# A change to a kernel

A Trainium2 kernel in Tile. Each change is traced through the code before it is run; then its result is given, and at the end why.

## The inputs

The reference program's inputs, by name, type and shape:

~~~text
L0_attn_resid: float32 [4, 512, 512]
L0_attn_Wq: float32 [512, 512]
L0_attn_Wk: float32 [512, 128]
L0_attn_Wv: float32 [512, 128]
L0_attn_Wo: float32 [512, 512]
L0_ffn_W_gate: float32 [1376, 512]
L0_ffn_W_up: float32 [1376, 512]
L0_ffn_W_down: float32 [512, 1376]
~~~

## The kernel

This version passes the check below.

~~~python
import math
from collections import deque
from contextlib import ExitStack
import numpy as np
import concourse.bass as bass
import concourse.tile as tile
from concourse import mybir
from concourse.bass import ts
from concourse.masks import make_identity
from concourse._compat import with_exitstack
F32 = mybir.dt.float32
AF = mybir.ActivationFunctionType
ALU = mybir.AluOpType
PSUM = bass.MemoryType.PSUM
B, T, D = 4, 512, 512
NH, NKV, DH = 32, 8, 16
FF = 1376
P = 128
NT = T // P
NK = D // P
NF = (FF + P - 1) // P
EPS = 1e-5
MASKED = -1e30
BIG = 3.0e38
HEAD_ROWS = np.array(
    [
        (4 * (4 * t + r) + 2 * u + hf) * DH + d
        for t in range(2)
        for u in range(2)
        for r in range(4)
        for hf in range(2)
        for d in range(DH)
    ]
)
KEY_ROWS = np.array([(4 * t + r) * DH + d for r in range(4) for t in range(2) for d in range(DH)])
ROTATE = [16 * hf + (d + 8) % 16 for hf in range(2) for d in range(DH)]
SWAP = [(d + 16) % 32 for d in range(32)]
GROUPS = [(b, m, hf) for b in range(B) for m in range(4) for hf in range(2)]
def rope_table():
    f = np.float32
    idx = np.arange(0, DH, 2, dtype=f) / f(DH)
    freq = f(1.0 / (2.0 * math.pi)) * np.power(f(500000.0), -idx)
    factor, lo, hi, length = f(32.0), f(1.0), f(4.0), f(1024.0)
    scaled = np.where(freq < lo / length, freq / factor, freq)
    smooth = np.clip((length * freq - lo) / (hi - lo), f(0.0), f(1.0))
    mixed = (f(1.0) - smooth) * (freq / factor) + smooth * freq
    freq = np.where((freq >= lo / length) & (freq <= hi / length), mixed, scaled).astype(f)
    phase = f(2.0 * math.pi) * np.arange(T, dtype=f)[None, :] * freq[:, None]
    cos, sin = np.cos(phase), np.sin(phase)
    row = np.arange(P)
    d = row % DH
    sign = np.where(d < DH // 2, -1.0, 1.0).astype(f)[:, None]
    first = (row % 32 < DH).astype(f)[:, None]
    ones = [(row % 32 == at).astype(f)[:, None] for at in (16, 0)]
    return np.concatenate([cos[d % 8], sin[d % 8] * sign, first, f(1.0) - first, *ones], axis=1).astype(f)
@with_exitstack
def preln_block_kernel(
    ctx: ExitStack,
    tc: tile.TileContext,
    x: bass.AP,
    wq: bass.AP,
    wk: bass.AP,
    wv: bass.AP,
    wo: bass.AP,
    wg: bass.AP,
    wu: bass.AP,
    wd: bass.AP,
    rope: bass.AP,
    out: bass.AP,
):
    nc = tc.nc
    const = ctx.enter_context(tc.tile_pool(name="const", bufs=1))
    work = ctx.enter_context(tc.tile_pool(name="work", bufs=1))
    small = ctx.enter_context(tc.tile_pool(name="small", bufs=4))
    ps_sc = ctx.enter_context(tc.tile_pool(name="ps_sc", bufs=1, space=PSUM))
    ps_av = ctx.enter_context(tc.tile_pool(name="ps_av", bufs=1, space=PSUM))
    ps_mm = ctx.enter_context(tc.tile_pool(name="ps_mm", bufs=3, space=PSUM))
    dram = ctx.enter_context(tc.tile_pool(name="dram", bufs=1, space=bass.MemoryType.DRAM))
    ctx.enter_context(tc.manual_schedule())
    ident = const.tile([P, P], F32, name="ident")
    make_identity(nc, ident)
    neghalf = const.tile([P, 1], F32, name="neghalf")
    nc.gpsimd.memset(neghalf, -0.5)
    mask = const.tile([P, T], F32, name="mask")
    nc.gpsimd.memset(mask, 0.0)
    nc.gpsimd.affine_select(
        out=mask[:, T - P :],
        in_=mask[:, T - P :],
        compare_op=ALU.is_ge,
        fill=MASKED,
        base=0,
        pattern=[[-1, P]],
        channel_multiplier=1,
    )
    shared = const.tile([P, 3, 2, NK, P], F32, name="shared")
    flat = shared.rearrange("p a b k m -> p (a b k m)")
    wq_sb = flat[:, : NK * D].rearrange("p (k m) -> p k m", k=NK)
    wk_sb, wv_sb = shared[:, 2, 0, :, :], shared[:, 2, 1, :, :]
    wo_sb = const.tile([P, NK, D], F32, name="wo_sb")
    wd_sb = const.tile([P, NF, D], F32, name="wd_sb")
    rope_sb = const.tile([P, 2 * T + 4], F32, name="rope_sb")
    cos, sin = rope_sb[:, 0:T], rope_sb[:, T : 2 * T]
    first, second, one16, one0 = (rope_sb[:, 2 * T + n : 2 * T + n + 1] for n in range(4))
    halves = (first, second)
    low = [const.tile([P, NT, P], F32, name=f"low{hf}") for hf in range(2)]
    homes = [const.tile([P, NF, T], F32, name=f"home{n}") for n in range(3)] + [wd_sb]
    spill = dram.tile([P, NF, T], F32, name="spill")
    def values(n):
        return homes[n][:, 8:11, :].rearrange("p a c -> p (a c)").rearrange("p (j g d) -> p j g d", j=NT, g=NKV)
    cx = [const.tile([P, T], F32, name=f"cx{m}") for m in range(4)]
    e0 = const.tile([P, 4, T], F32, name="e0")
    e1 = const.tile([P, 4, T], F32, name="e1")
    e2 = const.tile([P, 4, 2 * P], F32, name="e2")
    xnTs = {"": const.tile([P, NK, T], F32, name="xnT")}
    xnTs[1] = homes[3][:, :NK, :]
    def xnT_of(b):
        return xnTs.get(b, xnTs[""])
    pairs = [ps_sc.tile([P, 2, T], F32, name=f"sc{n}") for n in range(2)]
    sc = [pairs[r // 2][:, r % 2, :] for r in range(4)]
    av = ps_av.tile([P, T], F32, name="av")
    def load_w(t, src):
        nc.sync.dma_start(out=t, in_=src.rearrange("(k p) m -> p k m", p=P))
    full = deque()
    thin = [True]
    def bank():
        while len(full) > 1:
            full.popleft()()
        return ps_mm.tile([P, T], F32, tag="mm", name="mm")
    xr = {}
    def load_xr(b, i):
        t = work.tile([P, D], F32, tag="xr", name="xr", bufs=6)
        nc.sync.dma_start(out=t, in_=x[b, ts(i, P), :])
        xr[b, i] = t
    def statistics(src):
        st = small.tile([P, 6], F32, tag="st", name="st")
        mv = small.tile([P, 2], F32, tag="mv", name="mv")
        rstd = small.tile([P, 1], F32, tag="rstd", name="rstd")
        nc.vector.bn_stats(st, src)
        nc.vector.bn_aggr(mv, st)
        nc.vector.tensor_scalar(rstd, mv[:, 1:2], EPS, None, ALU.add)
        nc.gpsimd.tensor_tensor(rstd, rstd, neghalf, ALU.pow)
        return src, mv, rstd
    def normalised(dst, found):
        src, mv, rstd = found
        nc.vector.tensor_scalar(dst, src, mv[:, 0:1], rstd, ALU.subtract, ALU.mult)
    aside, later, later_act = deque(), deque(), deque()
    def do(queue, n=1):
        for _ in range(min(n, len(queue))):
            queue.popleft()()
    def transposed(xn, i, xnT):
        pt = bank()
        for k in range(NK):
            nc.tensor.transpose(pt[:, ts(k, P)], xn[:, ts(k, P)], ident)
        src = pt.rearrange("p (k q) -> p k q", k=NK)
        if i % 2 and not thin[0]:
            nc.vector.tensor_copy(xnT[:, :, ts(i, P)], src)
        else:
            nc.scalar.copy(xnT[:, :, ts(i, P)], src)
    def halved(products, finish):
        made = {}
        def one():
            made["ps"] = bank()
            for step in products[: len(products) // 2]:
                step(made["ps"])
        def two():
            for step in products[len(products) // 2 :]:
                step(made["ps"])
            if thin[0]:
                full.append(lambda: finish(made["ps"]))
            else:
                finish(made["ps"])
        return one, two
    def projected(w, m, xnT, finish):
        def product(ps, k):
            nc.tensor.matmul(ps, lhsT=w[:, k, ts(m, P)], rhs=xnT[:, k, :], start=k == 0, stop=k == NK - 1)
        one, two = halved([lambda ps, k=k: product(ps, k) for k in range(NK)], finish)
        return (1.72, one), (1.72, two)
    def rotated(ps, dst, engine=nc.gpsimd):
        rot = work.tile([P, T], F32, tag="rot", name="rot", bufs=4)
        nc.vector.stream_shuffle(rot, ps, ROTATE)
        engine.tensor_tensor(rot, rot, sin, ALU.mult)
        nc.vector.tensor_tensor(dst, ps, cos, ALU.mult)
        engine.tensor_tensor(dst, dst, rot, ALU.add)
    def projections(b, n, early=False):
        home, xa, found, xn = homes[n], {}, {}, {}
        xnT = xnT_of(b)
        def load(i):
            if early:
                xa[i] = xr[b, i]
            else:
                xa[i] = work.tile([P, D], F32, tag="xa", name="xa", bufs=4)
                nc.sync.dma_start(out=xa[i], in_=x[b, ts(i, P), :])
        def norm(i):
            if i < NT:
                found[i] = statistics(xa[i])
            if i > 0:
                xn[i - 1] = work.tile([P, D], F32, tag="xa", name="xa", bufs=4) if early else xa[i - 1]
                normalised(xn[i - 1], found[i - 1])
        def keys():
            def finish(ps):
                kr = work.tile([P, T], F32, tag="rot", name="kr", bufs=4)
                rotated(ps, kr, nc.vector if early else nc.gpsimd)
                def spread():
                    ks = work.tile([P, T], F32, tag="rot", name="ks", bufs=4)
                    nc.vector.stream_shuffle(ks, kr, SWAP)
                    for t, hf, src in ((0, 0, kr), (1, 1, kr), (0, 1, ks), (1, 0, ks)):
                        nc.gpsimd.tensor_scalar(
                            home[:, 4 + 2 * t + hf, :], src, halves[hf], (one16, one0)[hf], ALU.mult, ALU.add
                        )
                if early:
                    spread()
                else:
                    aside.appendleft(spread)
            return projected(wk_sb, 0, xnT, finish)
        def vals():
            def product(ps, i, k):
                nc.tensor.matmul(
                    ps[:, ts(i, P)],
                    lhsT=xnT[:, k, ts(i, P)],
                    rhs=wv_sb[:, k, :],
                    start=k == 0,
                    stop=k == NK - 1,
                )
            def finish(ps):
                nc.scalar.copy(
                    values(n)[:, :, :, DH : 2 * DH].rearrange("p i g d -> p (i g) d"),
                    ps.rearrange("p (a d) -> p a d", d=DH),
                )
            steps = [lambda ps, i=i, k=k: product(ps, i, k) for i in range(NT) for k in range(NK)]
            one, two = halved(steps, finish)
            return (1.8, one), (1.8, two)
        def queries(m):
            engine = nc.vector if early and m == 0 else nc.gpsimd
            return projected(wq_sb, m, xnT, lambda ps: rotated(ps, home[:, m, :], engine))
        def begin():
            for i in range(NT):
                load(i)
            for i in range(NT + 1):
                aside.append(lambda i=i: norm(i))
        def tail(i):
            while i not in xn:
                do(aside)
            transposed(xn[i], i, xnT)
        turned = [(0.45, lambda i=i: tail(i)) for i in range(NT)]
        rest = [*keys(), *queries(0), *vals()]
        for m in range(1, 4):
            rest += queries(m)
        return (0.0, begin), turned, rest
    def attended(b):
        found, xn = {}, {}
        def norm(i):
            if i < NT:
                found[i] = statistics(xr[b, i])
            if i > 0:
                xn[i - 1] = work.tile([P, D], F32, tag="xa", name="xn", bufs=4)
                normalised(xn[i - 1], found[i - 1])
        def outp(i):
            def product(ps, m):
                nc.tensor.matmul(ps, lhsT=cx[m][:, ts(i, P)], rhs=wo_sb[:, m, :], start=m == 0, stop=m == 3)
            def finish(ps):
                nc.vector.tensor_tensor(xr[b, i], ps, xr[b, i], ALU.add)
                aside.append(lambda: norm(i))
                if i == NT - 1:
                    aside.append(lambda: norm(NT))
            one, two = halved([lambda ps, m=m: product(ps, m) for m in range(4)], finish)
            return (1.72, one), (1.72, two)
        def tail(i):
            while i not in xn:
                do(aside)
            transposed(xn[i], i, xnTs[""])
        def begin():
            if (b, 0) not in xr:
                for i in range(NT):
                    load_xr(b, i)
        first = [(0.0, begin), *(step for i in range(NT) for step in outp(i))]
        return first, [(0.45, lambda i=i: tail(i)) for i in range(NT)]
    wgu = {}
    def load_f(c):
        if c >= B * NF or c in wgu:
            return
        f = c % NF
        n = min(P, FF - f * P)
        t = shared[:, c % 3, :, :, :]
        for a, w in enumerate((wg, wu)):
            load_w(t[:, a, :, :n], w[:, f * P : f * P + n])
        wgu[c] = t
    def hidden(b, n):
        gs = {}
        def half(f, a):
            c = b * NF + f
            m = min(P, FF - f * P)
            def product(ps, k):
                if a == 0 and k == 0:
                    load_f(c + 2)
                nc.tensor.matmul(
                    ps[:m, :], lhsT=wgu[c][:, a, k, :m], rhs=xnTs[""][:, k, :], start=k == 0, stop=k == NK - 1
                )
            def finish(ps):
                if a == 0:
                    gs[f] = work.tile([P, T], F32, tag="g", name="g", bufs=2)
                    nc.scalar.activation(gs[f][:m, :], ps[:m, :], AF.Tanh, scale=0.5)
                    nc.vector.scalar_tensor_tensor(gs[f][:m, :], gs[f][:m, :], 1.0, ps[:m, :], ALU.add, ALU.mult)
                else:
                    nc.vector.tensor_tensor(homes[n][:m, f, :], ps[:m, :], gs[f][:m, :], ALU.mult)
            one, two = halved([lambda ps, k=k: product(ps, k) for k in range(NK)], finish)
            return (1.72, one), (1.72, two)
        return [step for f in range(NF) for a in range(2) for step in half(f, a)]
    def down(b, n, tiles=range(NT)):
        py = {}
        def part(i, lo, hi):
            if lo == 0:
                py[i] = bank()
            for f in range(lo, hi):
                m = min(P, FF - f * P)
                nc.tensor.matmul(
                    py[i], lhsT=homes[n][:m, f, ts(i, P)], rhs=wd_sb[:m, f, :], start=f == 0, stop=f == NF - 1
                )
            if hi == NF:
                nc.vector.scalar_tensor_tensor(xr[b, i], py[i], 0.5, xr[b, i], ALU.mult, ALU.add)
                nc.sync.dma_start(out=out[b, ts(i, P), :], in_=xr[b, i])
        for i in tiles:
            for lo, hi in ((0, 2), (2, 4), (4, 6), (6, 8), (8, NF)):
                yield 0.858 * (hi - lo), lambda i=i, lo=lo, hi=hi: part(i, lo, hi)
    qa = {}
    def masked(g):
        if g >= len(GROUPS):
            return
        b, m, hf = GROUPS[g]
        qa[g] = work.tile([P, T], F32, tag="qa", name="qa", bufs=2)
        nc.gpsimd.tensor_scalar(qa[g], homes[HOME[b]][:, m, :], halves[hf], 1.0, ALU.mult, ALU.mult)
    def keys_of(g):
        b, m, hf = GROUPS[g]
        return homes[HOME[b]][:, 4 + 2 * (m // 2) + hf, :]
    def scores(g, at):
        if g >= len(GROUPS):
            return
        k = keys_of(g)
        for i, c in at:
            for r in range(4):
                rows = slice(32 * r, 32 * r + 32)
                n = P * (i + 1)
                nc.tensor.matmul(
                    sc[r][:, c : c + n], lhsT=qa[g][rows, ts(i, P)], rhs=k[rows, :n], start=True, stop=True
                )
    def greatest(g, at, lo, hi):
        if g >= len(GROUPS):
            return
        hf = GROUPS[g][2]
        copy = work.tile([P, 2, T], F32, tag="copy", name="copy", bufs=2)
        nc.scalar.copy(copy[:, :, lo:hi], pairs[1][:, :, lo:hi])
        def maxima(pair, src):
            for i, c in at:
                n = P * (i + 1)
                for r in range(2):
                    junk = work.tile([P, T], F32, tag="junk", name="junk")
                    row = 32 * (2 * pair + r) + 16 * (1 - hf)
                    nc.vector.tensor_tensor_reduce(
                        out=junk[:, :n],
                        in0=src[:, r, c : c + n],
                        in1=mask[:, T - n :],
                        scale=-1.0,
                        scalar=BIG,
                        op0=ALU.add,
                        op1=ALU.min,
                        accum_out=low[hf][:, i, row : row + 1],
                    )
        maxima(0, pairs[0])
        if lo == 0:
            do(full, len(full))
        maxima(1, copy)
        do(full, len(full))
    def lowered(g):
        if g >= len(GROUPS):
            return
        pt = bank()
        for i in range(NT):
            nc.tensor.transpose(pt[:, ts(i, P)], low[GROUPS[g][2]][:, i, :], ident)
        nc.vector.tensor_tensor(qa[g], qa[g], pt, ALU.add)
    def lowered_scores(g, at):
        k = keys_of(g)
        for j, c in at:
            for r in range(4):
                rows = slice(32 * r, 32 * r + 32)
                nc.tensor.matmul(
                    sc[r][:, c : c + T - P * j], lhsT=k[rows, ts(j, P)], rhs=qa[g][rows, P * j :], start=True, stop=True
                )
    def probabilities(at, e, width):
        for n in (1, 0):
            nc.scalar.activation(
                e[:, 2 * n : 2 * n + 2, :], pairs[n][:, :, :width], AF.Exp, scale=1.0 / math.sqrt(DH)
            )
        for j, c in at:
            nc.gpsimd.affine_select(
                out=e[:, :, c : c + P],
                in_=e[:, :, c : c + P],
                compare_op=ALU.is_ge,
                fill=0.0,
                base=0,
                pattern=[[0, 4], [1, P]],
                channel_multiplier=-1,
            )
    us = {}
    def averages(g):
        b, m, hf = GROUPS[g]
        v = values(HOME[b])
        for j, e, c in ((0, e0, 0), (1, e1, 0), (3, e1, 3 * P), (2, e2, 0)):
            n = T - P * j
            for r in range(4):
                nc.tensor.matmul(
                    av[32 * r : 32 * r + 32, P * j :],
                    lhsT=v[:, j, 4 * (m // 2) + r, DH * (1 - hf) : DH * (3 - hf)],
                    rhs=e[:, r, c : c + n],
                    start=j == 0,
                    stop=j == 2,
                )
        def low_half():
            us[m] = work.tile([P, T], F32, tag="us", name="us")
            nc.scalar.mul(cx[m], av, first)
            nc.scalar.mul(us[m], av, second)
        def high_half():
            nc.vector.scalar_tensor_tensor(cx[m], av, second, cx[m], ALU.mult, ALU.add)
            nc.vector.scalar_tensor_tensor(us[m], av, first, us[m], ALU.mult, ALU.add)
        def inverse():
            us[m, "r"] = work.tile([P, T], F32, tag="inv", name="inv")
            nc.vector.stream_shuffle(us[m, "r"], us[m], SWAP)
        def reciprocal(n):
            r = us[m, "r"][:, ts(n, 2 * P)]
            nc.vector.reciprocal(r, r)
            nc.gpsimd.tensor_tensor(cx[m][:, ts(n, 2 * P)], cx[m][:, ts(n, 2 * P)], r, ALU.mult)
        if hf == 0:
            later_act.append(low_half)
        else:
            later.append(lambda: (high_half(), inverse()))
            later.append(lambda: reciprocal(0))
            later.append(lambda: reciprocal(1))
    HOME = {0: 0, 1: 1, 2: 2, 3: 1}
    def load_columns(t, src, lo, hi):
        nc.sync.dma_start(out=t[:, :, lo:hi], in_=src[:, lo:hi].rearrange("(k p) m -> p k m", p=P))
    for i in range(NT):
        load_xr(0, i)
    load_w(wk_sb, wk)
    nc.sync.dma_start(out=rope_sb, in_=rope)
    load_columns(wq_sb, wq, 0, P)
    (begin1, turned1, rest1), (begin2, turned2, rest2), (begin3, turned3, rest3) = (
        projections(b, b) for b in range(1, B)
    )
    begin, turned, start = projections(0, 0, early=True)
    begin[1]()
    do(aside, len(aside))
    begin1[1]()
    load_w(wv_sb, wv)
    load_columns(wq_sb, wq, P, D)
    load_w(wo_sb, wo)
    for t in low:
        nc.gpsimd.memset(t, 0.0)
    nc.gpsimd.memset(values(0), 1.0)
    thin[0] = False
    for cost, step in turned:
        step()
    for cost, step in start[:1]:
        step()
    do(aside, len(aside))
    for n in range(1, 4):
        nc.gpsimd.memset(values(n), 1.0)
    for cost, step in start[1:4]:
        step()
    masked(0)
    for cost, step in start[4:6]:
        step()
    rounds = (((3, 0),), 0, T), (((2, 0), (0, 3 * P)), 0, T), (((1, 2 * P),), 2 * P, T)
    thin[0] = True
    for at, steps in zip(rounds, ([*start[6:8]], [*start[8:10]], [*turned1, *rest1[:2]])):
        scores(0, at[0])
        greatest(0, *at)
        for cost, step in steps:
            step()
    masked(1)
    lowered(0)
    for cost, step in start[10:]:
        step()
    def fill(steps, upto, done):
        while steps and done + steps[0][0] / 2 <= upto:
            cost, step = steps.popleft()
            step()
            done += cost
        return done
    def slot(b, steps):
        steps = deque(steps)
        total = sum(cost for cost, _ in steps)
        shares = [0.17, 0.15, 0.17, 0.17, 0.17, 0.17] if b == 0 else [0.19, 0.17, 0.19, 0.2, 0.25]
        done, part, n = 0.0, 0.0, 0
        thin[0] = b == 0
        def gap():
            nonlocal done, part, n
            part += shares[n % len(shares)]
            n += 1
            done = fill(steps, total * part / 8, done)
        for g in range(8 * b, 8 * b + 8):
            if g % 8 == 7:
                do(aside, len(aside))
            lowered_scores(g, ((0, 0),))
            probabilities(((0, 0),), e0, T)
            do(later)
            if not thin[0]:
                do(aside)
            gap()
            at, lo, hi = rounds[0]
            scores(g + 1, at)
            greatest(g + 1, at, lo, hi)
            do(aside)
            gap()
            lowered_scores(g, ((1, 0), (3, 3 * P)))
            probabilities(((1, 0), (3, 3 * P)), e1, T)
            do(later_act)
            do(later)
            if not thin[0]:
                do(aside)
            gap()
            at, lo, hi = rounds[1]
            scores(g + 1, at)
            greatest(g + 1, at, lo, hi)
            if thin[0]:
                do(aside)
            gap()
            at, lo, hi = rounds[2]
            lowered_scores(g, ((2, 0),))
            scores(g + 1, at)
            greatest(g + 1, at, lo, hi)
            probabilities(((2, 0),), e2, 2 * P)
            masked(g + 2)
            gap()
            if thin[0]:
                averages(g)
                lowered(g + 1)
                do(aside)
                gap()
            else:
                lowered(g + 1)
                averages(g)
        thin[0] = False
        do(full, len(full))
        for cost, step in steps:
            step()
        do(later, len(later))
    def after(step):
        return 0.0, step
    def spilled():
        nc.scalar.dma_start(out=spill, in_=homes[3])
    def load_down():
        whole = FF // P
        load_w(wd_sb[:, :whole, :], wd[: whole * P, :])
        nc.sync.dma_start(out=wd_sb[: FF - whole * P, whole, :], in_=wd[whole * P :, :])
    def restored():
        nc.scalar.dma_start(out=homes[1], in_=spill)
    slot(0, [begin2, *rest1[2:], *turned2, begin3, *rest2, *turned3, *rest3[:-4]])
    before, behind = attended(0)
    tiles = list(down(0, 0))
    cut = len(tiles) // 2
    firsts = after(lambda: (load_f(0), load_f(1)))
    layer = hidden(0, 0)
    slot(
        1,
        [
            *before,
            *rest3[-4:],
            firsts,
            *behind,
            *layer[:4],
            after(spilled),
            *layer[4:20],
            after(load_down),
            *layer[20:],
            *tiles[:cut],
        ],
    )
    before, behind = attended(1)
    tiles, others = list(down(1, 0)), tiles[cut:]
    slot(2, [after(restored), *before, *others, *behind, *hidden(1, 0), *tiles[:cut]])
    before, behind = attended(2)
    tiles, others = list(down(2, 2)), tiles[cut:]
    slot(3, [*before, *others, *behind, *hidden(2, 2), *tiles[:cut]])
    before, behind = attended(3)
    for cost, step in [*before, *tiles[cut:], *behind, *hidden(3, 0), *down(3, 0)]:
        step()
        do(aside)
def kernel(**inputs):
    import concourse.bacc as _bacc
    from concourse.bass_utils import run_bass_kernel_spmd as _run
    a = {name: np.asarray(v) for name, v in inputs.items()}
    arrays = {
        "x": a["L0_attn_resid"],
        "wq": a["L0_attn_Wq"][:, HEAD_ROWS],
        "wk": a["L0_attn_Wk"][:, KEY_ROWS],
        "wv": a["L0_attn_Wv"],
        "wo": a["L0_attn_Wo"][HEAD_ROWS, :],
        "wg": a["L0_ffn_W_gate"].T,
        "wu": a["L0_ffn_W_up"].T,
        "wd": a["L0_ffn_W_down"].T,
        "rope": rope_table(),
    }
    nc = _bacc.Bacc("TRN2", target_bir_lowering=False, num_devices=1)
    sent, args = {}, []
    for name, v in arrays.items():
        v = np.ascontiguousarray(v)
        sent[f"in_{name}"] = v
        args.append(nc.dram_tensor(f"in_{name}", v.shape, mybir.dt.from_np(v.dtype), kind="ExternalInput").ap())
    args.append(nc.dram_tensor("out_0", (B, T, D), F32, kind="ExternalOutput").ap())
    with tile.TileContext(nc) as tc:
        preln_block_kernel(tc, *args)
    r = _run(nc, [sent], core_ids=[0])
    return r.results[0]["out_0"]
~~~

## The check

Each version is built for the chip and then run in the instruction-level simulator with its race detector on. The run must end, and the outputs must be finite and agree with the reference within bounds. A version can fail by a data race, a semaphore race, a deadlock, NaN or inf, wrong values, a read of memory that it has not written, or a refusal by the build. The simulator fills memory that was never written with NaN and refuses most reads of bytes that still belong to an earlier tile. Tile gives a tile its slot at its first write; tiles of one tag take their slots in the order in which the code first writes them, while other ready work may be reordered; a deadlock over slots is found when the kernel is built. The race detector takes semaphore waits and drains, with what follows from them, as order. Queue order serves between TensorE's matmuls and transposes, except in the row-tile case below; on another engine it does not order a compute instruction's write after an earlier compute instruction's read, whatever the distance. It also counts as data races, when nothing orders them, two engines on one PSUM bank and 32-partition quadrant, reads included; two matmuls from different row tiles of one tiling mode into one bank and quadrant; and two Pool instructions in which different Q7 cores both read or both write the same 16 partitions, the cores being counted from each operand's start partition. A wait on an engine's compute instruction covers its earlier compute instructions. Most reads of SBUF or PSUM bytes last written under another tensor's name are refused, padding included.

## Change 1, to the kernel above

~~~diff
--- before.py
+++ after.py
@@ -102,7 +102,8 @@
     cos, sin = rope_sb[:, 0:T], rope_sb[:, T : 2 * T]
     first, second, one16, one0 = (rope_sb[:, 2 * T + n : 2 * T + n + 1] for n in range(4))
     halves = (first, second)
-    low = [const.tile([P, NT, P], F32, name=f"low{hf}") for hf in range(2)]
+    low = [const.tile([P, 32], F32, name=f"low{n}") for n in range(3)]
+    lowest = [dram.tile([P, 32], F32, name=f"lowest{n}") for n in range(2)]
     homes = [const.tile([P, NF, T], F32, name=f"home{n}") for n in range(3)] + [wd_sb]
     spill = dram.tile([P, NF, T], F32, name="spill")
     def values(n):
@@ -116,7 +117,7 @@
     def xnT_of(b):
         return xnTs.get(b, xnTs[""])
     pairs = [ps_sc.tile([P, 2, T], F32, name=f"sc{n}") for n in range(2)]
-    sc = [pairs[r // 2][:, r % 2, :] for r in range(4)]
+    plain, less = pairs
     av = ps_av.tile([P, T], F32, name="av")
     def load_w(t, src):
         nc.sync.dma_start(out=t, in_=src.rearrange("(k p) m -> p k m", p=P))
@@ -326,79 +327,83 @@
         if g >= len(GROUPS):
             return
         b, m, hf = GROUPS[g]
-        qa[g] = work.tile([P, T], F32, tag="qa", name="qa", bufs=2)
+        qa[g] = work.tile([P, T], F32, tag="qa", name="qa", bufs=3)
         nc.gpsimd.tensor_scalar(qa[g], homes[HOME[b]][:, m, :], halves[hf], 1.0, ALU.mult, ALU.mult)
     def keys_of(g):
         b, m, hf = GROUPS[g]
         return homes[HOME[b]][:, 4 + 2 * (m // 2) + hf, :]
-    def scores(g, at):
+    def rows_of(r):
+        return slice(32 * r, 32 * r + 32)
+    def plain_score(g, r, i, dst):
+        k = keys_of(g)[rows_of(r), : P * (i + 1)]
+        nc.tensor.matmul(dst, lhsT=qa[g][rows_of(r), ts(i, P)], rhs=k, start=True, stop=True)
+    def less_score(g, r, j, dst):
+        k = keys_of(g)[rows_of(r), ts(j, P)]
+        nc.tensor.matmul(dst, lhsT=k, rhs=qa[g][rows_of(r), P * j :], start=True, stop=True)
+    def both_scores(h, g, visit):
+        for c, i, j, heads in visit:
+            if h < len(GROUPS):
+                for r in heads:
+                    plain_score(h, r, i, plain[:, r % 2, c : c + P * (i + 1)])
+            for r in (2, 3) if heads[0] == 0 else (0, 1):
+                less_score(g, r, j, less[:, r % 2, c : c + T - P * j])
+    def greatest(g, r, i, src):
+        n = P * (i + 1)
+        junk = work.tile([P, T], F32, tag="junk", name="junk")
+        nc.vector.tensor_tensor_reduce(
+            out=junk[:, :n],
+            in0=src,
+            in1=mask[:, T - n :],
+            scale=-1.0,
+            scalar=BIG,
+            op0=ALU.add,
+            op1=ALU.min,
+            accum_out=low[g % 3][:, NT * r + i : NT * r + i + 1],
+        )
+    def all_greatest(h, visit):
+        if h < len(GROUPS):
+            for c, i, j, heads in visit:
+                for r in heads:
+                    greatest(h, r, i, plain[:, r % 2, c : c + P * (i + 1)])
+        do(full, len(full))
+    def last_visit(h, g):
+        for r in range(4):
+            if h < len(GROUPS):
+                plain_score(h, r, 1, pairs[r // 2][:, r % 2, 2 * P :])
+            less_score(g, r, 2, pairs[r // 2][:, r % 2, : 2 * P])
+        for n in (1, 0):
+            exponentials(e2[:, 2 * n : 2 * n + 2, :], pairs[n][:, :, : 2 * P])
+        causal(e2, 0)
+        masked(g + 3)
+        if h < len(GROUPS):
+            for r in range(4):
+                greatest(h, r, 1, pairs[r // 2][:, r % 2, 2 * P :])
+        do(full, len(full))
+    def turned_round(g):
         if g >= len(GROUPS):
             return
-        k = keys_of(g)
-        for i, c in at:
-            for r in range(4):
-                rows = slice(32 * r, 32 * r + 32)
-                n = P * (i + 1)
-                nc.tensor.matmul(
-                    sc[r][:, c : c + n], lhsT=qa[g][rows, ts(i, P)], rhs=k[rows, :n], start=True, stop=True
-                )
-    def greatest(g, at, lo, hi):
+        t = small.tile([P, 32], F32, tag="turned", name="turned", bufs=2)
+        nc.vector.transpose(t, low[g % 3])
+        nc.sync.dma_start(out=lowest[g % 2], in_=t)
+    def laid_out(g):
         if g >= len(GROUPS):
             return
-        hf = GROUPS[g][2]
-        copy = work.tile([P, 2, T], F32, tag="copy", name="copy", bufs=2)
-        nc.scalar.copy(copy[:, :, lo:hi], pairs[1][:, :, lo:hi])
-        def maxima(pair, src):
-            for i, c in at:
-                n = P * (i + 1)
-                for r in range(2):
-                    junk = work.tile([P, T], F32, tag="junk", name="junk")
-                    row = 32 * (2 * pair + r) + 16 * (1 - hf)
-                    nc.vector.tensor_tensor_reduce(
-                        out=junk[:, :n],
-                        in0=src[:, r, c : c + n],
-                        in1=mask[:, T - n :],
-                        scale=-1.0,
-                        scalar=BIG,
-                        op0=ALU.add,
-                        op1=ALU.min,
-                        accum_out=low[hf][:, i, row : row + 1],
-                    )
-        maxima(0, pairs[0])
-        if lo == 0:
-            do(full, len(full))
-        maxima(1, copy)
-        do(full, len(full))
-    def lowered(g):
-        if g >= len(GROUPS):
-            return
-        pt = bank()
+        rows = qa[g].rearrange("(r s) (i a q) -> r s i a q", r=4, i=NT, a=4)[:, 16 * (1 - GROUPS[g][2])]
+        src = lowest[g % 2].rearrange("(a u r i) q -> u i r a q", a=4, u=2, r=4)[0]
         for i in range(NT):
-            nc.tensor.transpose(pt[:, ts(i, P)], low[GROUPS[g][2]][:, i, :], ident)
-        nc.vector.tensor_tensor(qa[g], qa[g], pt, ALU.add)
-    def lowered_scores(g, at):
-        k = keys_of(g)
-        for j, c in at:
-            for r in range(4):
-                rows = slice(32 * r, 32 * r + 32)
-                nc.tensor.matmul(
-                    sc[r][:, c : c + T - P * j], lhsT=k[rows, ts(j, P)], rhs=qa[g][rows, P * j :], start=True, stop=True
-                )
-    def probabilities(at, e, width):
-        for n in (1, 0):
-            nc.scalar.activation(
-                e[:, 2 * n : 2 * n + 2, :], pairs[n][:, :, :width], AF.Exp, scale=1.0 / math.sqrt(DH)
-            )
-        for j, c in at:
-            nc.gpsimd.affine_select(
-                out=e[:, :, c : c + P],
-                in_=e[:, :, c : c + P],
-                compare_op=ALU.is_ge,
-                fill=0.0,
-                base=0,
-                pattern=[[0, 4], [1, P]],
-                channel_multiplier=-1,
-            )
+            nc.sync.dma_start(out=rows[:, i], in_=src[i])
+    def exponentials(dst, src):
+        nc.scalar.activation(dst, src, AF.Exp, scale=1.0 / math.sqrt(DH))
+    def causal(e, c):
+        nc.gpsimd.affine_select(
+            out=e[:, :, c : c + P],
+            in_=e[:, :, c : c + P],
+            compare_op=ALU.is_ge,
+            fill=0.0,
+            base=0,
+            pattern=[[0, 4], [1, P]],
+            channel_multiplier=-1,
+        )
     us = {}
     def averages(g):
         b, m, hf = GROUPS[g]
@@ -460,23 +465,40 @@
     for cost, step in start[:1]:
         step()
     do(aside, len(aside))
-    for n in range(1, 4):
-        nc.gpsimd.memset(values(n), 1.0)
     for cost, step in start[1:4]:
         step()
     masked(0)
+    for n in range(1, 4):
+        nc.gpsimd.memset(values(n), 1.0)
     for cost, step in start[4:6]:
         step()
-    rounds = (((3, 0),), 0, T), (((2, 0), (0, 3 * P)), 0, T), (((1, 2 * P),), 2 * P, T)
+    low_heads, high_heads = (0, 1), (2, 3)
+    visits = (
+        ((0, 3, 0, low_heads),),
+        ((0, 3, 0, high_heads),),
+        ((0, 2, 1, low_heads), (3 * P, 0, 3, low_heads)),
+        ((0, 2, 1, high_heads), (3 * P, 0, 3, high_heads)),
+    )
     thin[0] = True
-    for at, steps in zip(rounds, ([*start[6:8]], [*start[8:10]], [*turned1, *rest1[:2]])):
-        scores(0, at[0])
-        greatest(0, *at)
-        for cost, step in steps:
-            step()
-    masked(1)
-    lowered(0)
-    for cost, step in start[10:]:
+    opening = deque([*start[6:], *turned1, *rest1[:4]])
+    for h in range(2):
+        masked(h)
+        for entries in (((0, 3),), ((0, 2), (3 * P, 0)), ((0, 1),)):
+            for c, i in entries:
+                for r in range(4):
+                    plain_score(h, r, i, pairs[r // 2][:, r % 2, c : c + P * (i + 1)])
+            for r in range(4):
+                for c, i in entries:
+                    greatest(h, r, i, pairs[r // 2][:, r % 2, c : c + P * (i + 1)])
+            do(full, len(full))
+            for _ in range(3 if len(opening) > 4 else 2):
+                if opening:
+                    opening.popleft()[1]()
+        turned_round(h)
+        if h == 0:
+            laid_out(0)
+    masked(2)
+    for cost, step in opening:
         step()
     def fill(steps, upto, done):
         while steps and done + steps[0][0] / 2 <= upto:
@@ -487,56 +509,40 @@
     def slot(b, steps):
         steps = deque(steps)
         total = sum(cost for cost, _ in steps)
-        shares = [0.17, 0.15, 0.17, 0.17, 0.17, 0.17] if b == 0 else [0.19, 0.17, 0.19, 0.2, 0.25]
-        done, part, n = 0.0, 0.0, 0
+        done, part = 0.0, 0.0
+        groups = range(8 * b, 8 * b + 8)
         thin[0] = b == 0
         def gap():
-            nonlocal done, part, n
-            part += shares[n % len(shares)]
-            n += 1
-            done = fill(steps, total * part / 8, done)
-        for g in range(8 * b, 8 * b + 8):
+            nonlocal done, part
+            part += total / 40
+            done = fill(steps, part, done)
+        for g in groups:
+            h = g + 2
             if g % 8 == 7:
                 do(aside, len(aside))
-            lowered_scores(g, ((0, 0),))
-            probabilities(((0, 0),), e0, T)
-            do(later)
-            if not thin[0]:
-                do(aside)
-            gap()
-            at, lo, hi = rounds[0]
-            scores(g + 1, at)
-            greatest(g + 1, at, lo, hi)
+            laid_out(g + 1)
+            for n, visit in enumerate(visits):
+                both_scores(h, g, visit)
+                heads = slice(0, 2) if n % 2 else slice(2, 4)
+                exponentials((e0, e0, e1, e1)[n][:, heads, :], less)
+                if n == 1:
+                    causal(e0, 0)
+                if n == 3:
+                    causal(e1, 0)
+                    causal(e1, 3 * P)
+                all_greatest(h, visit)
+                if n == 2:
+                    do(later_act)
+                if n in (0, 1, 3):
+                    do(later)
+                if n in (0, 2) or not thin[0]:
+                    do(aside)
+                gap()
+            last_visit(h, g)
+            turned_round(h)
             do(aside)
             gap()
-            lowered_scores(g, ((1, 0), (3, 3 * P)))
-            probabilities(((1, 0), (3, 3 * P)), e1, T)
-            do(later_act)
-            do(later)
-            if not thin[0]:
-                do(aside)
-            gap()
-            at, lo, hi = rounds[1]
-            scores(g + 1, at)
-            greatest(g + 1, at, lo, hi)
-            if thin[0]:
-                do(aside)
-            gap()
-            at, lo, hi = rounds[2]
-            lowered_scores(g, ((2, 0),))
-            scores(g + 1, at)
-            greatest(g + 1, at, lo, hi)
-            probabilities(((2, 0),), e2, 2 * P)
-            masked(g + 2)
-            gap()
-            if thin[0]:
-                averages(g)
-                lowered(g + 1)
-                do(aside)
-                gap()
-            else:
-                lowered(g + 1)
-                averages(g)
+            averages(g)
         thin[0] = False
         do(full, len(full))
         for cost, step in steps:
@@ -544,6 +550,8 @@
         do(later, len(later))
     def after(step):
         return 0.0, step
+    def woven(before, others, behind):
+        return [before[0], *others[:2], *before[1:], *others[2:-1], *behind, others[-1]]
     def spilled():
         nc.scalar.dma_start(out=spill, in_=homes[3])
     def load_down():
@@ -552,7 +560,7 @@
         nc.sync.dma_start(out=wd_sb[: FF - whole * P, whole, :], in_=wd[whole * P :, :])
     def restored():
         nc.scalar.dma_start(out=homes[1], in_=spill)
-    slot(0, [begin2, *rest1[2:], *turned2, begin3, *rest2, *turned3, *rest3[:-4]])
+    slot(0, [begin2, *rest1[4:], *turned2, begin3, *rest2, *turned3, *rest3[:-4]])
     before, behind = attended(0)
     tiles = list(down(0, 0))
     cut = len(tiles) // 2
@@ -561,8 +569,10 @@
     slot(
         1,
         [
-            *before,
-            *rest3[-4:],
+            before[0],
+            *rest3[-4:-2],
+            *before[1:],
+            *rest3[-2:],
             firsts,
             *behind,
             *layer[:4],
@@ -575,12 +585,12 @@
     )
     before, behind = attended(1)
     tiles, others = list(down(1, 0)), tiles[cut:]
-    slot(2, [after(restored), *before, *others, *behind, *hidden(1, 0), *tiles[:cut]])
+    slot(2, [after(restored), *woven(before, others, behind), *hidden(1, 0), *tiles[:cut]])
     before, behind = attended(2)
     tiles, others = list(down(2, 2)), tiles[cut:]
-    slot(3, [*before, *others, *behind, *hidden(2, 2), *tiles[:cut]])
+    slot(3, [*woven(before, others, behind), *hidden(2, 2), *tiles[:cut]])
     before, behind = attended(3)
-    for cost, step in [*before, *tiles[cut:], *behind, *hidden(3, 0), *down(3, 0)]:
+    for cost, step in [*woven(before, tiles[cut:], behind), *hidden(3, 0), *down(3, 0)]:
         step()
         do(aside)
 def kernel(**inputs):
~~~

### Trace

1. Hunks in order.
 - `low` becomes three [P, 32] tiles, and DRAM tiles `lowest0/1` are added.
 - `sc` is replaced by `plain, less = pairs`, two banks each.
 - `qa` goes from 2 to 3 buffers. `scores`, `lowered_scores` and `greatest` become per-head functions, and `probabilities` becomes `exponentials` and `causal`. The `copy` tag and the PE turn of `low` go, and a DVE transpose plus DMAs through `lowest` (`turned_round`, `laid_out`) replace them.
 - The `values` memsets move behind `masked(0)`. The opening does groups 0 and 1, with deque `opening`.
 - `slot` runs four `visits` and a `last_visit` per group, two groups ahead, with 5 gaps of `total / 40`.
 - `rest1[4:]`, the order of `rest3[-4:]`, and `woven` change the step lists.

2. Is every byte of `low` written before `nc.vector.transpose(t, low[g % 3])`? `accum_out` writes column `NT * r + i`, from 0 to 15. The retained `for t in low: nc.gpsimd.memset(t, 0.0)` now covers three tiles of 32 columns, so columns 16..31 hold zeros. Group h uses `low[h % 3]`, transposed in the same trip; the next writer is h+3.

3. Does the layout through DRAM match? By the Trainium skill's VectorE page the DVE transpose works on separate 32×32 blocks, so t[32a + c, q] = low[32a + q, c] with c = 4r + i. Splitting the row as `(a u r i)` gives a = 4, u = 2, r = 4, i = 4, and u = 0 selects c < 16. `src[i]` is [r, a, q] = [4, 4, 32]. The destination is partitions 32r + 16(1−hf), columns 128i + 32a + q, shape [4, 4, 32]. Query 32a + q of tile i lands where it should. Partitions step in dim 0 only (32 rows), and later dims stay in the row, as the DMA page demands.

4. Is overwriting instead of adding right? `masked` multiplies by `halves[hf]`, so row 16(1−hf) of each 32 is zero. `keys_of` has its one at row 16 for hf = 0 and row 0 for hf = 1: the same row. The plain scores need zero there. Group g+1 has its plain scores in trip g−1 (h = g+1), and `laid_out(g + 1)` comes at the start of trip g. In the opening, `laid_out(0)` follows all of group 0's rounds and `laid_out(1)` comes in trip 0. The order holds.

5. Ring positions. In trip g, `lowest[g % 2]` is written for g+2; its reader for g was `laid_out(g)` in trip g−1. The reader in trip g uses the other tile, written in trip g−1. Both are pool tiles, so dependencies are recorded. `qa` with three slots: `masked(g + 3)` follows `less_score(g, r, 2, …)`, the last read of qa[g]. `masked(0)` is called twice; the first tile is written and never read, so nothing holds its slot.

6. PSUM row tiles. Visit 0: heads 0, 1 write plain banks 0, 1; heads 2, 3 write less banks 0, 1. Visit 1 puts row tile 2 into plain bank 0, where row tile 0 wrote. Is there more than queue order? DVE `greatest` reads that bank after the first matmul, and the next write waits for that read. In `less` the ACT exponential does the same. In visit 2, row tile 0 writes columns 0..384 and 384..512; visit 3's first matmul overlaps only part, but same-bank accesses of two engines are serialized, so it follows both DVE reads. `last_visit` puts row tile r in bank r alone, 256 + 256 columns, after reads of all four banks. ACT then DVE read the same banks there, also serialized within one tile. For g = 30, 31 `plain` is untouched until `last_visit`. No conflict remains.

7. Values of `e`. Visits 0, 1 fill e0 heads 2, 3 then 0, 1 with 512 columns (j = 0). Visits 2, 3 fill e1 with 384 (j = 1) + 128 (j = 3). e2 gets 256 (j = 2). The causal cuts at 0, at 0 and 3P, and at 0 are the diagonals, and `averages` reads those offsets.

8. Opening steps. `start[6:]` is 6, `turned1` 4, `rest1[:4]` 4: 14. Pops are 3, 3, 3, 3, 2, 0. `masked(1)` needs query tile 0 and `masked(2)` query tile 1, finished by `do(full…)` in the second round. Batch 1's keys finish in the fifth round; `spread` runs in trip 0's first `do(aside)`, well before `plain_score(8…)` in trip 6. `masked(10)` in trip 7 needs batch 1's query 1, among the first entries of slot 0. The memsets of `values(1..3)` still precede any `vals` finish of those batches.

9. Does `cx` survive until `outp` reads it? The next batch's first `low_half` is emitted in trip 1 at n == 2, after 7 gaps, 7/40 of the total. Slot 1: 13.76 + 6.88 + 1.8 + 75.68 + 18.88 = 117.0, so 20.5. The last `outp` step starts at 15.48, and 15.48 + 0.86 fits. Slots 2 and 3 total 129.0, giving 22.6 against about 16.3. All reads come first. Later queues also fit: `later` holds three entries and n = 0, 1, 3 empties it; `later_act` runs before the next `averages`.

10. `homes`: `restored` overwrites homes[1] in slot 2 after batch 1's last read in trip 15; `masked(24)` comes in trip 21. In slot 1 the queries of batch 3 finish before `firsts` reloads `shared` chunks 0, 1, before `behind` rewrites `xnT`, and before `spilled`.

11. `woven` and slots. `others[:2]` opens py[2] (parts 0..4), then four `outp` banks pass before its rest. Later py[3] stays open across four `tail` banks, until `others[-1]`. Tag `mm` has 3 buffers. Could that deadlock? With strict rotation the third new tile would want the held bank, whose release lies behind it on PE. Slots however come from a free pool: one bank stays held and the other two are freed by each finish or copy, emitted at once with `thin[0]` False. So two banks suffice. `xr` keeps its old demand: (0,2), (0,3) and four new tiles make 6 of 6, with `begin` still first. `xn` uses 4 of 4.

12. Space and legality. `copy` frees 8 KiB and `low` nearly 4 KiB; `qa` adds 2 KiB. The reduce takes one PSUM and one SBUF tensor input, which VectorE allows. The fp32 DVE transpose is SBUF to SBUF; the Trainium skill does not say which dtypes it takes.

13. Weighing. No ordering gap, stale read or layout error was found. The riskiest new access is the `laid_out` DMA into qa, closed by its two-trip pipeline and the recorded dependencies on `lowest` and the plain matmuls. The remaining doubts are bank allocation under `woven` and builder rules for the transpose. The forecast is that it passes.

Verdict before the run: it passes the check (chance of passing: 77 in 100).

### Result

The version passed the check.

## Why change 1 passed

A near version failed with a data race:

~~~text
PsumBankConflict: PSUM bank conflict (core 0): PE WRITE(sc0_110) and the earlier PE WRITE(sc0_110) both use PSUM bank 0, partitions 0-31, and nothing orders them: the earlier instruction is PE instruction #151 and engine PE is only synchronized with PE instructions through #148. PSUM collision: two Tensor Engine matmuls from different row tiles (stationary operands at SBUF partitions 64 and 0, tiling mode 32x128) write the same PSUM bank quadrant (partitions 0-127 and 0-127) without ordering. The PE array runs different row tiles of one tiling mode concurrently; on trn2 this is NRT error 1004 (PSUM_COLLISION) at 4 or more fp32 columns per matmul and silently wrong sums at 1-2 columns.
[cut]
~~~

From that version to this one (the hunks that bear on the fault; one other is left out):

~~~diff
--- before.py
+++ after.py
@@ -367,4 +367,17 @@
                     greatest(h, r, i, plain[:, r % 2, c : c + P * (i + 1)])
         do(full, len(full))
+    def last_visit(h, g):
+        for r in range(4):
+            if h < len(GROUPS):
+                plain_score(h, r, 1, pairs[r // 2][:, r % 2, 2 * P :])
+            less_score(g, r, 2, pairs[r // 2][:, r % 2, : 2 * P])
+        for n in (1, 0):
+            exponentials(e2[:, 2 * n : 2 * n + 2, :], pairs[n][:, :, : 2 * P])
+        causal(e2, 0)
+        masked(g + 3)
+        if h < len(GROUPS):
+            for r in range(4):
+                greatest(h, r, 1, pairs[r // 2][:, r % 2, 2 * P :])
+        do(full, len(full))
     def turned_round(g):
         if g >= len(GROUPS):
@@ -466,5 +479,4 @@
         ((0, 2, 1, low_heads), (3 * P, 0, 3, low_heads)),
         ((0, 2, 1, high_heads), (3 * P, 0, 3, high_heads)),
-        ((0, 1, 2, high_heads), (2 * P, 1, 2, low_heads)),
     )
     thin[0] = True
@@ -512,13 +524,6 @@
             for n, visit in enumerate(visits):
                 both_scores(h, g, visit)
-                if n == 4:
-                    exponentials(
-                        e2.rearrange("p (h r) c -> p r h c", h=2), less.rearrange("p r (h c) -> p r h c", h=2)
-                    )
-                    causal(e2, 0)
-                    masked(g + 3)
-                else:
-                    heads = slice(0, 2) if n % 2 else slice(2, 4)
-                    exponentials((e0, e0, e1, e1)[n][:, heads, :], less)
+                heads = slice(0, 2) if n % 2 else slice(2, 4)
+                exponentials((e0, e0, e1, e1)[n][:, heads, :], less)
                 if n == 1:
                     causal(e0, 0)
@@ -527,13 +532,15 @@
                     causal(e1, 3 * P)
                 all_greatest(h, visit)
-                if n == 4:
-                    turned_round(h)
                 if n == 2:
                     do(later_act)
                 if n in (0, 1, 3):
                     do(later)
-                if n in (0, 2, 4) or not thin[0]:
+                if n in (0, 2) or not thin[0]:
                     do(aside)
                 gap()
+            last_visit(h, g)
+            turned_round(h)
+            do(aside)
+            gap()
             averages(g)
         thin[0] = False
~~~

The rule comes from the message and the Trainium skill's PSUM page: two TensorE matmuls from different row tiles of one tiling mode must not write one bank and quadrant unordered, and queue order does not serve there.

The near version's fifth visit, `((0, 1, 2, high_heads), (2 * P, 1, 2, low_heads))`, went through `both_scores`, which writes `plain[:, r % 2, c : …]`. Heads 2 and 0 thus wrote bank 0 at columns 0..256 and 256..512 with no read between them. The message shows this: stationary partitions 64 and 0, tile `sc0_110`. A recount gives 150 TensorE instructions before that visit (40 before the opening, 32 opening scores, 36 opening steps, 24 in four visits, 18 in the gaps). #151 is therefore its first matmul, head 2 at partition 64. `less` had the mirrored pair, heads 0 and 2.

`last_visit` instead writes `pairs[r // 2][:, r % 2, …]` for both products of head r, so each of the four banks sees only one row tile. In the other visits a bank changes row tile only after the DVE `greatest` or the ACT `exponentials` has read it. The next matmul waits for that read, which followed the earlier matmul. The kernel before the change kept head r in its own bank through `sc`.

The trace in hindsight. Step 6 decided it: it asked whether more than queue order separates row tiles, found the reads between visits, and saw that "`last_visit` puts row tile r in bank r alone". The near run confirms that this was the critical place, although step 13 ranked the `laid_out` DMA as riskier.

The recounts agree: 14 opening steps, 7 gaps, and totals of 117.0 and 129.0.

Step 11 rested on reading slots as a free pool, and step 12 left open the dtype of the DVE transpose. The pass settles both for the build and the simulator; a chip run is not run.

To carry over. When scores of several heads are repacked into fewer PSUM banks, list for each bank the row tile of every matmul in issue order. Wherever the row tile changes, look for a read by another engine that the later matmul waits on.
